# Start-up layer-norm Newton step moved from GpSimd to the Vector engine, and clip combining shifted later within the shared-FFN groups

A Trainium2 kernel in raw Bass, reviewed for correctness before it was run.

## The reference

~~~python
import numpy as np
import jax
import jax.numpy as jnp
def _softmax(x, axis=-1):
    return jax.nn.softmax(x, axis=axis)
def _gelu(x):
    return jax.nn.gelu(x, approximate=True)
def _silu(x):
    return jax.nn.silu(x)
def _sigmoid(x):
    return jax.nn.sigmoid(x)
def _layernorm(x, axis=-1, eps=1e-05):
    m = jnp.mean(x, axis=axis, keepdims=True)
    v = jnp.var(x, axis=axis, keepdims=True)
    return (x - m) / jnp.sqrt(v + eps)
def _scatter_add(tgt, idx, src, axis=0):
    return tgt.at[idx].add(src)
def _segment_sum(src, seg, n):
    return jax.ops.segment_sum(src, seg, n)
kernel_name = 'mk_audio_tower_d1_tok_audfeat1024_r4_31e672'
def setup_inputs(seed: int=0):
    np.random.seed(seed)
    _w = jnp.asarray
    def _rec_inputs():
        import jax
        import jax.numpy as jnp
        _rk = jax.random.key(seed)
        x = -0.000123307 + 1.00004 * jax.random.normal(jax.random.fold_in(_rk, 1), (32, 375, 80), jnp.float32)
        return x
    x = _rec_inputs()
    def _L0_tok_setup():
        import jax, jax.numpy as jnp
        import numpy as np
        NUM_FRAMES = 8
        STRIDE = 4
        BN_EPS = 1e-05
        key = jax.random.key(seed)
        ks = jax.random.split(key, 7)
        B, L, D = (32, 1024, 80)
        H1, H2 = (256, 256)
        x = jax.random.normal(ks[0], (B, L, D), dtype=jnp.float32)
        W1 = jax.random.normal(ks[1], (D * NUM_FRAMES, H1), dtype=jnp.float32) * (1.0 / np.sqrt(D * NUM_FRAMES))
        b1 = jax.random.normal(ks[2], (H1,), dtype=jnp.float32) * 0.01
        W2 = jax.random.normal(ks[3], (H1, H2), dtype=jnp.float32) * (1.0 / np.sqrt(H1))
        b2 = jax.random.normal(ks[4], (H2,), dtype=jnp.float32) * 0.01
        gamma = 1.0 + 0.1 * jax.random.normal(ks[5], (H2,), dtype=jnp.float32)
        beta = 0.1 * jax.random.normal(ks[6], (H2,), dtype=jnp.float32)
        return {'x': x, 'W1': W1, 'b1': b1, 'W2': W2, 'b2': b2, 'gamma': gamma, 'beta': beta}
    _L0_tok_all = _L0_tok_setup()
    _L0_tok_in = {k: v for k, v in _L0_tok_all.items() if k in ('W1', 'b1', 'W2', 'b2', 'gamma', 'beta')}
    del _L0_tok_all
    def _L0_attn_setup():
        import jax, jax.numpy as jnp
        import numpy as np
        B, S, D_IN = (2, 512, 256)
        H, D_HEAD = (16, 64)
        key = jax.random.key(seed)
        k1, k2, k3 = jax.random.split(key, 3)
        x = jax.random.normal(k1, (B, S, D_IN), dtype=jnp.float32)
        kernel = jax.random.normal(k2, (3, H, D_IN, D_HEAD), dtype=jnp.float32) * np.float32(np.sqrt(2.0 / D_IN))
        WO = jax.random.normal(k3, (1, H * D_HEAD, D_IN), dtype=jnp.float32) * np.float32(np.sqrt(2.0 / (H * D_HEAD)))
        return {'x': x, 'kernel': kernel, 'WO': WO}
    _L0_attn_all = _L0_attn_setup()
    _L0_attn_in = {k: v for k, v in _L0_attn_all.items() if k in ('kernel', 'WO')}
    del _L0_attn_all
    def _L0_ffn_setup():
        import jax, jax.numpy as jnp
        import numpy as np
        H, F, E_SHARED, E_ROUTED, K = (256, 1024, 1, 8, 2)
        def _expert(x, w_up, w_down):
            h = jax.nn.gelu(jnp.einsum('bsh,hf->bsf', x, w_up), approximate=False)
            return jnp.einsum('bsf,fh->bsh', h, w_down)
        key = jax.random.key(seed)
        ks = jax.random.split(key, 6)
        x = jax.random.normal(ks[0], (4, 512, H), dtype=jnp.float32)
        s = 0.02
        shared_up = jax.random.normal(ks[1], (E_SHARED, H, F), dtype=jnp.float32) * s
        shared_down = jax.random.normal(ks[2], (E_SHARED, F, H), dtype=jnp.float32) * s
        routed_up = jax.random.normal(ks[3], (E_ROUTED, H, F), dtype=jnp.float32) * s
        routed_down = jax.random.normal(ks[4], (E_ROUTED, F, H), dtype=jnp.float32) * s
        router_w = jax.random.normal(ks[5], (H, E_ROUTED), dtype=jnp.float32) * s
        return {'x': x, 'shared_up': shared_up, 'shared_down': shared_down, 'routed_up': routed_up, 'routed_down': routed_down, 'router_w': router_w}
    _L0_ffn_all = _L0_ffn_setup()
    _L0_ffn_in = {k: v for k, v in _L0_ffn_all.items() if k in ('shared_up', 'shared_down', 'routed_up', 'routed_down', 'router_w')}
    del _L0_ffn_all
    return {'x': x, 'L0_tok_W1': _L0_tok_in['W1'], 'L0_tok_b1': _L0_tok_in['b1'], 'L0_tok_W2': _L0_tok_in['W2'], 'L0_tok_b2': _L0_tok_in['b2'], 'L0_tok_gamma': _L0_tok_in['gamma'], 'L0_tok_beta': _L0_tok_in['beta'], 'L0_attn_kernel': _L0_attn_in['kernel'], 'L0_attn_WO': _L0_attn_in['WO'], 'L0_ffn_shared_up': _L0_ffn_in['shared_up'], 'L0_ffn_shared_down': _L0_ffn_in['shared_down'], 'L0_ffn_routed_up': _L0_ffn_in['routed_up'], 'L0_ffn_routed_down': _L0_ffn_in['routed_down'], 'L0_ffn_router_w': _L0_ffn_in['router_w']}
def reference(x, L0_tok_W1, L0_tok_b1, L0_tok_W2, L0_tok_b2, L0_tok_gamma, L0_tok_beta, L0_attn_kernel, L0_attn_WO, L0_ffn_shared_up, L0_ffn_shared_down, L0_ffn_routed_up, L0_ffn_routed_down, L0_ffn_router_w):
    import jax
    import jax.numpy as jnp
    def _L0_tok_ref(x, W1, b1, W2, b2, gamma, beta):
        import jax, jax.numpy as jnp
        import numpy as np
        NUM_FRAMES = 8
        STRIDE = 4
        BN_EPS = 1e-05
        B, L, D = x.shape
        remove_top = L - NUM_FRAMES
        if remove_top < 0:
            pad = -remove_top
        else:
            pad = STRIDE - remove_top % STRIDE
        xp = jnp.pad(x, ((0, 0), (0, pad), (0, 0)))
        Lp = L + pad
        num_slices = 1 + (Lp - NUM_FRAMES) // STRIDE
        idx = np.arange(num_slices)[:, None] * STRIDE + np.arange(NUM_FRAMES)[None, :]
        win = xp[:, idx, :].reshape(B, num_slices, NUM_FRAMES * D)
        h = jax.nn.relu(jnp.einsum('bsk,kh->bsh', win, W1) + b1)
        h = jax.nn.relu(jnp.einsum('bsk,kh->bsh', h, W2) + b2)
        mean = jnp.mean(h, axis=(0, 1))
        var = jnp.var(h, axis=(0, 1))
        out = (h - mean) * jax.lax.rsqrt(var + BN_EPS) * gamma + beta
        return out
    def _L0_attn_ref(x, kernel, WO):
        import jax, jax.numpy as jnp
        import numpy as np
        B, S, D_IN = (2, 512, 256)
        H, D_HEAD = (16, 64)
        b, s, _ = x.shape
        h, d = (kernel.shape[1], kernel.shape[3])
        q = jnp.einsum('bsm,hmd->bhsd', x, kernel[0])
        k = jnp.einsum('bsm,hmd->bhsd', x, kernel[1])
        v = jnp.einsum('bsm,hmd->bhsd', x, kernel[2])
        scale = jnp.float32(1.0 / (d * d * h))
        scores = jnp.einsum('bhsd,bhtd->bhst', q, k) * scale
        attn = jax.nn.softmax(scores, axis=-1)
        out = jnp.einsum('bhst,bhtd->bhsd', attn, v)
        out = jnp.transpose(out, (0, 2, 3, 1)).reshape(b, s, d * h)
        out = jnp.einsum('bsf,fm->bsm', out, WO[0])
        return out
    def _L0_ffn_ref(x, shared_up, shared_down, routed_up, routed_down, router_w):
        import jax, jax.numpy as jnp
        import numpy as np
        H, F, E_SHARED, E_ROUTED, K = (256, 1024, 1, 8, 2)
        def _expert(x, w_up, w_down):
            h = jax.nn.gelu(jnp.einsum('bsh,hf->bsf', x, w_up), approximate=False)
            return jnp.einsum('bsf,fh->bsh', h, w_down)
        shared_out = jnp.zeros_like(x)
        for i in range(E_SHARED):
            shared_out = shared_out + _expert(x, shared_up[i], shared_down[i])
        probs = jax.nn.softmax(jnp.einsum('bsh,he->bse', x, router_w), axis=-1)
        top_k_prob, top_k_idx = jax.lax.top_k(probs, K)
        onehot = jax.nn.one_hot(top_k_idx, E_ROUTED, dtype=x.dtype)
        gates = jnp.einsum('bsk,bske->bse', top_k_prob, onehot)
        routed_out = jnp.zeros_like(x)
        for e in range(E_ROUTED):
            y = _expert(x, routed_up[e], routed_down[e])
            routed_out = routed_out + gates[..., e:e + 1] * y
        return shared_out + routed_out + x
    h = _L0_tok_ref(x, L0_tok_W1, L0_tok_b1, L0_tok_W2, L0_tok_b2, L0_tok_gamma, L0_tok_beta)
    h = h + _L0_attn_ref(_layernorm(h, axis=-1), L0_attn_kernel, L0_attn_WO)
    h = h + _L0_ffn_ref(_layernorm(h, axis=-1), L0_ffn_shared_up, L0_ffn_shared_down, L0_ffn_routed_up, L0_ffn_routed_down, L0_ffn_router_w)
    return h
_drawn_inputs = setup_inputs
def setup_inputs(seed=0):
    import zlib
    import numpy as np
    out = dict(_drawn_inputs(seed))
    spreads = {}
    factors = {'L0_tok_b1': 4.562,
     'L0_tok_b2': 4.993,
     'L0_ffn_routed_up': 4.305,
     'L0_ffn_routed_down': 4.206,
     'L0_ffn_router_w': 4.758}
    for name, (base, spread) in spreads.items():
        noise = np.random.default_rng([zlib.crc32(name.encode()), seed]).standard_normal(out[name].shape)
        drawn = base * np.exp(spread * noise) if base else spread * noise
        out[name] = jnp.asarray(drawn.astype(out[name].dtype))
    for name, factor in factors.items():
        out[name] = (out[name] * factor).astype(out[name].dtype)
    return out
~~~

## The kernel before

This version passed the check below.

Parts that the change does not touch are left out, as marked.

~~~python
from contextlib import ExitStack
import concourse.bass as bass
from concourse import mybir
ALU = mybir.AluOpType
ACT = mybir.ActivationFunctionType
F32 = mybir.dt.float32
F32R = mybir.dt.float32r
I32 = mybir.dt.int32
U32 = mybir.dt.uint32
AX = mybir.AxisListType.X
P = 128
EPS = 1e-5
HI, LO = 0, 1
PASSES = ((HI, HI), (HI, LO), (LO, HI))
class Chain:
    def __init__(self, eng, sem, start=0):
        self.eng, self.sem, self.start, self.n = eng, sem, start, 0
    def then(self, ins):
        self.n += 1
        ins.then_inc(self.sem, 1)
        self.eng.wait_ge(self.sem, self.start + self.n)
def audio_tower_kernel(nc, x, W1, b1, W2, b2, gamma, beta, qkv_w, WO, sh_up, sh_down, rt_up, rt_down, router_w, out):
    B, L, D = x.shape
    STRIDE, FRAMES = 4, 8
    KF = STRIDE * D
    SL = 1 + (L + STRIDE - (L - FRAMES) % STRIDE - FRAMES) // STRIDE
    FG = SL + 1
    TP = 96
    GPITCH = TP + 2
    HD = W2.shape[1]
    MC = HD // P
    GB = 4
    NG = B // GB
    N = GB * TP
    NT = B * TP
    _, H, _, DH = qkv_w.shape
    NJ = H // 2
    SCALE = 1.0 / (DH * DH * H)
    F = sh_up.shape[2]
    FC = F // P
    E = rt_up.shape[0]
    ET = 256
    MAXT = -(-B * SL // ET)
    CAP = MAXT * ET
    KC = (112, 112, 96)
    KO = (0, 112, 224)
    ln_out = nc.dram_tensor("ln_out", (NG, P, 2, MC * N), F32).ap()
    slots = nc.dram_tensor("slots", (E * CAP, HD), F32).ap()
    base = nc.dram_tensor("base", (NG, TP, GB * HD), F32).ap()
    with ExitStack() as ctx:
        def sb(c, name, shape, dt=F32):
            return c.enter_context(nc.sbuf_tensor(name, shape, dt))
        def ps(c, name, shape, dt=F32):
            return c.enter_context(nc.psum_tensor(name, shape, dt))
        def sem(c, name):
            return c.enter_context(nc.semaphore(name))
# ... lines 57 to 70 left out
        with ExitStack() as c:
# ... lines 72 to 112 left out
            block = c.enter_context(nc.Block())
            def in_pairs(eng, step):
                with eng.Fori(0, NG // 2 - 1) as i:
                    step(i * 2, 0)
                    step(i * 2 + 1, 1)
# ... lines 118 to 255 left out
            def _(dve):
# ... lines 257 to 302 left out
                dve.wait_ge(vec_in, 64)
                chain.then(dve.tensor_tensor(bn_scale[:, :], bn_scale[:, :], gam[:, :], ALU.mult))
                chain.then(dve.tensor_tensor(bn_shift[:, :], mv[:, :, 0], bn_scale[:, :], ALU.mult))
                chain.then(dve.tensor_tensor(bn_shift[:, :], bet[:, :], bn_shift[:, :], ALU.subtract))
        x_rows = sb(ctx, "x_rows", [TP, GB, HD])
# ... lines 308 to 339 left out
        affine = sem(ctx, "affine")
        ln = [{k: sem(ctx, "ln%d_%s" % (i + 1, k)) for k in
               ("sq", "log", "root", "square", "scaled", "halved", "rstd", "out", "hi", "lo")} for i in range(2)]
        stored = sem(ctx, "stored")
        kept = sem(ctx, "kept")
# ... lines 345 to 359 left out
        with ExitStack() as c:
            NU = 2 * NJ
            VW = 2 * P
# ... lines 363 to 373 left out
            sq = [sb(c, "sq1", [P, MC, N]), sq2]
            var = [sb(c, "var1", [P, N]), var2]
            rstd = [sb(c, "rstd1", [P, N]), rstd2]
            zeros = sb(c, "zeros", [P, HD])
            s_ps = ps(c, "s_ps", [TP, 2, 512])
# ... lines 379 to 388 left out
            recip_done = sem(c, "recip_done")
            scaled = sem(c, "scaled")
            turned = sem(c, "p_turned")
            turned_out = sem(c, "p_turned_out")
# ... lines 393 to 405 left out
            def bank_of(tile):
                if tile[0] == "v" and tile[1].isdigit():
                    return int(tile[2]) % 2
                return 1 if tile[0] == "k" or tile in ("mean1", "mean2", "router", "logits", "rank") else 0
            SERIES = {"start": ["mean1", "var1", "q0", "k0"], "drain": ["mean2", "var2", "router", "xt0", "xt1", "logits", "rank"]}
            SERIES.update({kind: tiles(kind) for kind in ("first", "middle", "last")})
            def number(g, tile, back=0):
# ... lines 413 to 428 left out
                return before + size["last"] + series["drain"].index(tile) + 1
            def ge(eng, s, value):
                if not (isinstance(value, int) and value <= 0):
                    eng.wait_ge(s, value)
            def begin(pe, g, tile):
                ge(pe, taken[bank_of(tile)], number(g, tile) - 1)
            def mean_tile(pe, g, i, n):
                tile = "mean%d" % (i + 1)
                pe.wait_ge(*((affine, n + 1) if i == 0 else (h_added, n + 1)))
                begin(pe, g, tile)
                for m in range(MC):
                    ins = pe.matmul(pj_ps[:, 1, 0:N], mean_w[:, :], hT[:, m, gcols(n)], start=(m == 0), stop=(m == 1))
                ins.then_inc(filled[1], 1)
            def var_tile(pe, g, i, n):
                tile = "var%d" % (i + 1)
                pe.wait_ge(ln[i]["sq"], n + 1)
                begin(pe, g, tile)
                for m in range(MC):
                    ins = pe.matmul(pj_ps[:, 0, 0:N], mean_w[:, :], sq[i][:, m, :], start=(m == 0), stop=(m == 1))
                ins.then_inc(filled[0], 1)
            def router_tile(pe, g, n):
                pe.wait_ge(ln[1]["out"], n + 1)
                begin(pe, g, "router")
                for m in range(MC):
# ... lines 453 to 468 left out
            def rank_tile(pe, g, n):
# ... lines 470 to 480 left out
                ins.then_inc(filled[1], 1)
            def square(act, g, i, n):
                act.wait_ge(taken[1], number(g, "mean%d" % (i + 1)))
                ge(act, ln[i]["rstd"], n)
                act.activation(sq[i][:, :, :], dev[i][:, :, :], ACT.Square).then_inc(ln[i]["sq"], 1)
            def root(act, g, i, n):
                act.wait_ge(filled[0], number(g, "var%d" % (i + 1)))
                ge(act, ln[i]["scaled"], n)
                act.activation(var[i][:, :], pj_ps[:, 0, 0:N], ACT.Identity, bias=eps_c[:, :]).then_inc(taken[0], 1)
                act.wait_ge(taken[0], number(g, "var%d" % (i + 1)))
                ge(act, ln[i]["out"], n)
                act.activation(rstd[i][:, :], var[i][:, :], ACT.Ln).then_inc(ln[i]["log"], 1)
                act.wait_ge(ln[i]["log"], n + 1)
                act.activation(rstd[i][:, :], rstd[i][:, :], ACT.Exp, scale=-0.5).then_inc(ln[i]["root"], 1)
            def halve(act, i, n):
                act.wait_ge(ln[i]["scaled"], n + 1)
                t = sq[i][:, 0, :]
                act.activation(t, t, ACT.Identity, bias=half3_c[:, :], scale=-0.5).then_inc(ln[i]["halved"], 1)
            def hi(act, g, i, n):
                act.wait_ge(ln[i]["out"], n + 1)
                if i == 0:
                    for b in range(2):
                        if not (isinstance(g, int) and g < 0):
                            act.wait_ge(filled[b], number(g, "v3%d" % (2 + b)))
                    act.activation(xg[:, HI, :, :], dev[0][:, :, :], ACT.Copy).then_inc(ln[0]["hi"], 1)
                else:
                    ge(act, stored, n * 16)
                    act.activation(split2[:, HI, :, :], dev[1][:, :, :], ACT.Copy).then_inc(ln[1]["hi"], 1)
            def take_rows(act, g, r, n):
                act.wait_ge(filled[0], number(g, "xt%d" % r))
# ... lines 511 to 517 left out
            def deviation(dve, g, i, n):
                dve.wait_ge(filled[1], number(g, "mean%d" % (i + 1)))
                ge(dve, ln[i]["lo"], n)
                if i == 1:
                    ge(dve, kept, n)
# ... lines 523 to 527 left out
            def normalise(dve, i, n):
                dve.wait_ge(ln[i]["rstd"], n + 1)
                for m in range(MC):
                    ins = dve.tensor_tensor(dev[i][:, m, :], dev[i][:, m, :], rstd[i][:, :], ALU.mult)
                ins.then_inc(ln[i]["out"], 1)
            def lo(dve, i, n):
                dve.wait_ge(ln[i]["hi"], n + 1)
                to = (xg, split2)[i]
                dve.tensor_tensor(to[:, LO, :, :], dev[i][:, :, :], to[:, HI, :, :], ALU.subtract
                                  ).then_inc(ln[i]["lo"], 1)
            def take_router(dve, g):
                dve.wait_ge(filled[1], number(g, "router"))
                dve.tensor_copy(lgT[:, :], pj_ps[:, 1, 0:N]).then_inc(taken[1], 1)
            R_STEPS = 11
            R_AFTER = {"max": 1, "shift": 2, "recip": 3, "scale": 4, "top": 5, "index": 6, "expert": 7, "masks": 8,
                       "both": 9, "pick": 10, "slots": 11}
            wide = lambda a: a.unsqueeze(2).broadcast_to(small)
            def route(dve, n, step, at=None):
# ... lines 546 to 560 left out
                elif step == "scale":
                    done(dve.tensor_tensor(ex[:, :, :], ex[:, :, :], wide(row_sum[:, :]), ALU.mult))
                elif step == "top":
                    dve.sem_inc(probs_there, 1)
                    for b in range(GB):
                        ins = dve.max(out=tops[:, b, :], in_=ex[:, b, :])
                    done(ins)
                elif step == "index":
                    dve.tensor_copy(top_p[:, bass.ds(n * GB, GB), :], tops[:, :, 0:2])
                    for b in range(GB):
                        ins = dve.max_index(out=top_i[:, b, :], in_max=tops[:, b, :], in_values=ex[:, b, :])
                    done(ins)
                elif step == "expert":
                    done(dve.tensor_copy(idx[:, :, :], top_i[:, :, 0:2]))
                elif step == "masks":
                    every = numbers[:, :].unsqueeze(1).broadcast_to(small)
                    for k in range(2):
                        ins = dve.tensor_tensor(mask[:, k, :, :], idx[:, :, k:k + 1].broadcast_to(small), every, ALU.is_equal)
                    done(ins)
                elif step == "both":
                    dve.tensor_tensor(both[:, :, :], mask[:, 0, :, :], mask[:, 1, :, :], ALU.add).then_inc(masks_done, 1)
                elif step == "rank":
                    ranks = at[:, 0:GB * E].rearrange("p (b e) -> p b e", e=E)
                    done(dve.tensor_tensor(rank[:, :, :], ranks, next_row[:, :].unsqueeze(1).broadcast_to(small), ALU.add))
                elif step == "pick":
                    for k in range(2):
                        ins = dve.tensor_tensor(pick[:, k, :, :], mask[:, k, :, :], rank[:, :, :], ALU.mult)
                    done(ins)
                elif step == "slots":
                    dve.tensor_reduce(slot_f[:, :, :], pick[:, :, :, :], AX, ALU.add).then_inc(slots_known, 1)
                    ge(dve, scattered, n * (2 * GB * 16))
                    dve.wait_ge(slots_known, n + 1)
                    dve.tensor_copy(slot[:, :, bass.ds(n * GB, GB)], slot_f[:, :, :])
                    dve.tensor_copy(slot_now[:, :, :], slot_f[:, :, :]).then_inc(slots_set, 1)
            def take_ranks(dve, g, n):
                dve.wait_ge(filled[1], number(g, "rank"))
                route(dve, n, "rank", pj_ps[0:TP, 1, 0:(GB + 1) * E])
                dve.wait_ge(r_chain, n * R_STEPS + 10)
                dve.tensor_tensor(next_row[:, :], next_row[:, :], pj_ps[0:TP, 1, GB * E:(GB + 1) * E], ALU.add
                                  ).then_inc(taken[1], 1)
            def take_logits(dve, g, n):
                dve.wait_ge(filled[1], number(g, "logits"))
                route(dve, n, "copy", pj_ps[0:TP, 1, :].rearrange("p (b e) -> p b e", b=GB)[:, :, 0:E])
                dve.wait_ge(r_chain, n * R_STEPS + 1)
                dve.sem_inc(taken[1], 1)
            def newton(pool, i, n, step):
                t = sq[i][:, 0, :]
                if step == 0:
                    pool.wait_ge(ln[i]["root"], n + 1)
                    pool.tensor_tensor(t, rstd[i][:, :], rstd[i][:, :], ALU.mult).then_inc(ln[i]["square"], 1)
                    pool.wait_ge(ln[i]["square"], n + 1)
                    pool.tensor_tensor(t, t, var[i][:, :], ALU.mult).then_inc(ln[i]["scaled"], 1)
                else:
                    pool.wait_ge(ln[i]["halved"], n + 1)
                    pool.tensor_tensor(rstd[i][:, :], rstd[i][:, :], t, ALU.mult).then_inc(ln[i]["rstd"], 1)
            def keep(pool, n):
                pool.wait_ge(ln[1]["out"], n + 1)
                pool.tensor_tensor(hT[:, :, gcols(n)], hT[:, :, gcols(n)], dev[1][:, :, :], ALU.add).then_inc(kept, 1)
            def scatter(pool, n, i, rows_at):
                if i == 0:
                    pool.wait_ge(slots_set, n + 1)
                    pool.wait_ge(taken[0], rows_at)
                    pool.wait_ge(cleared, E * 16)
                    pool.sem_inc(sending, 1)
                b, k = divmod(i, 2)
                pool.indirect_dma_start(
                    out=slots, out_offset=bass.IndirectOffsetOnAxis(ap=slot_now[0:SL, k, b:b + 1], axis=0),
                    in_=x_rows[0:SL, b, :], in_offset=None).then_inc(scattered, 16)
            def load_split(sp, g):
                sp.dma_start(sx[:, :, :, :].rearrange("p s m n -> p s (m n)").bitcast(F32),
                             ln_out[bass.ds(g, 1)].rearrange("o p s n -> p (o s) n")).then_inc(sx_in, 16)
            def store_split(sp, n):
                sp.wait_ge(ln[1]["lo"], n + 1)
                sp.dma_start(ln_out[bass.ds(n, 1)].rearrange("o p s n -> p (o s) n"),
                             split2[:, :, :, :].rearrange("p s m n -> p s (m n)").bitcast(F32)).then_inc(stored, 16)
            def run(eng, start, group, drain):
                start()
                group(0, False, True)
                with eng.Fori(1, NG - 1) as g:
                    group(g, True, True)
                group(NG - 1, True, False)
                drain()
            @block.sync
            def _(sp):
                sp.wait_ge(ring_zero, 4)
                sp.dma_start(rw[:, :, 0:E], router_w.rearrange("(c p) e -> p c e", p=P)).then_inc(rw_in, 16)
                sp.dma_start(raw2[:, 0:2048].rearrange("p (c n) -> p c n", c=MC),
                             sh_up[0].rearrange("(c p) n -> p c n", p=P)).then_inc(raw2_in, 16)
                sp.dma_start(raw2[:, 2048:4096].rearrange("p (c n) -> p c n", c=FC),
                             sh_down[0].rearrange("(c p) n -> p c n", p=P)).then_inc(raw2_in, 16)
                for e in range(E):
                    sp.dma_start(slots[e * CAP:(e + 1) * CAP, :].rearrange("(a p) n -> p a n", p=P),
                                 zeros[:, :].unsqueeze(1).broadcast_to([P, CAP // P, HD])).then_inc(cleared, 16)
                with sp.Fori(0, NG - 1) as g:
                    store_split(sp, g)
                sp.wait_ge(cleared, E * 16)
# ... lines 657 to 659 left out
            def _(pe):
# ... lines 661 to 682 left out
                def scores(g, u):
                    j, half = divmod(u, 2)
                    if not half:
                        for t in range(2):
                            pe.wait_ge(taken[t], number(g, "qk"[t] + str(j), back=0 if j else 1))
                    ge(pe, shifted, g * NU + (u - 1))
                    for i in range(2):
# ... lines 690 to 693 left out
                def turn(g, u):
                    ge(pe, turned_out, g * NU + u)
                    pe.wait_ge(scaled, g * NU + (u + 1))
                    for i in range(4):
                        ins = pe.transpose(t_ps[:, i * TP:(i + 1) * TP], prob[:, u % 4, i, :], ident[0:TP, 0:TP])
# ... lines 699 to 724 left out
                def group(g, behind, ahead):
                    V = {0: "00 01", 1: "02 03", 3: "10 11", 5: "12 13", 7: "20 21", 9: "22 23", 11: "30 31", 12: "32 33"}
                    for s in range(NU):
# ... lines 728 to 736 left out
                        for lag, what in ((2, turn), (3, values)):
# ... lines 738 to 741 left out
                            if s == NU - 1 and lag == 2 and ahead:
                                pe.wait_ge(ln[0]["lo"], g + 2)
                                qk_tile(g, "q0")
                        if s in (13, 14):
# ... lines 746 to 769 left out
                def start():
# ... lines 771 to 773 left out
                    pe.wait_ge(tri_set, 2)
                    pe.wait_ge(ln[0]["lo"], 1)
                    qk_tile(-1, "q0")
                    qk_tile(-1, "k0")
# ... lines 778 to 788 left out
            def _(act):
# ... lines 790 to 823 left out
                def group(g, behind, ahead):
                    V = {0: "00", 1: "02", 3: "10", 5: "12", 7: "20", 9: "22", 11: "30", 12: "32"}
                    for s in range(NU):
                        if s == 6 and behind:
                            square(act, g, 1, g - 1)
                        if s == 7 and behind:
                            root(act, g, 1, g - 1)
                        if s % 2 == 0 and s // 2 + 1 < NJ:
                            take_q(g, s // 2 + 1, g)
# ... lines 833 to 845 left out
                        if ahead:
                            if s == 0:
                                normalise_batch(g + 1)
                            if s == 2:
                                square(act, g, 0, g + 1)
                            if s == 4:
                                root(act, g, 0, g + 1)
                            if s == 6:
                                halve(act, 0, g + 1)
# ... lines 855 to 872 left out
                def start():
                    normalise_batch(0)
                    square(act, -1, 0, 0)
                    root(act, -1, 0, 0)
                    halve(act, 0, 0)
                    hi(act, -1, 0, 0)
# ... lines 879 to 890 left out
            def _(dve):
# ... lines 892 to 919 left out
                def total(g, u):
                    dve.wait_ge(exp_done, g * NU + (u + 1))
                    ge(dve, scaled, g * NU + (u - 1))
                    dve.tensor_reduce(sm[:, u % 2, :], prob[:, u % 4, :, 0:SL], AX, ALU.add).then_inc(sum_done, 1)
                    dve.wait_ge(sum_done, g * NU + (u + 1))
                    dve.reciprocal(rc[:, u % 2, :], sm[:, u % 2, :]).then_inc(recip_done, 1)
                def take_o(g, u):
# ... lines 927 to 929 left out
                    for h in range(2):
                        rows = slice(h * DH, (h + 1) * DH)
                        clips = slice(2 * half, 2 * half + 2)
                        ins = dve.tensor_tensor(oT[rows, j % 2, LO, clips, :], o4[rows, :, h, :],
                                                oT[rows, j % 2, HI, clips, :], ALU.subtract)
                    ins.then_inc(o_lo, 1)
                def routing(s, place, n):
# ... lines 937 to 940 left out
                def group(g, behind, ahead):
                    V = {0: "01", 1: "03", 3: "11", 5: "13", 7: "21", 9: "23", 11: "31", 12: "33"}
# ... lines 943 to 956 left out
                        if s in V:
                            take_v(g, "v" + V[s])
                        if s >= 3:
                            take_o(g, s - 3)
                        elif behind:
                            take_o(g - 1, NU + s - 3)
                        if s == NU - 1 and behind:
                            take_ranks(dve, g, g - 1)
                        if s == NU - 1 and ahead:
                            take_k(g, 0, g + 1)
                        if s == 3 and behind:
                            add(g - 1)
                        if ahead:
                            if s == 1:
                                deviation(dve, g, 0, g + 1)
                            if s == 10:
                                normalise(dve, 0, g + 1)
                        if behind:
                            if s == 5:
                                deviation(dve, g, 1, g - 1)
                            if s == 9:
                                normalise(dve, 1, g - 1)
                            if s == 10:
                                lo(dve, 1, g - 1)
                                take_router(dve, g)
                            if s == 11:
                                take_logits(dve, g, g - 1)
                            routing(s, 2, g - 1)
                        if not ahead and s >= 14:
                            shared_lo(s - 14)
                def shared_lo(q):
                    dve.wait_ge(sh_hi, q + 1)
                    cols = slice(q * 1024, (q + 1) * 1024)
                    dve.tensor_tensor(wA[:, LO, cols], raw2[:, cols], wA[:, HI, cols], ALU.subtract)
                def start():
                    for e in range(E):
                        dve.memset(next_row[:, e:e + 1], float(e * CAP))
                        ins = dve.memset(numbers[:, e:e + 1], float(e))
                    ins.then_inc(numbers_set, 1)
                    dve.wait_ge(numbers_set, 1)
                    deviation(dve, -1, 0, 0)
                    normalise(dve, 0, 0)
                    lo(dve, 0, 0)
                    dve.wait_ge(ring_zero, 4)
                    take_k(-1, 0, 0)
                def drain():
                    g = NG - 1
                    total(g, NU - 1)
                    take_o(g, NU - 3)
                    shared_lo(2)
                    shared_lo(3)
                    take_o(g, NU - 2)
                    take_o(g, NU - 1)
                    add(g)
                run(dve, start, group, drain)
            @block.gpsimd
            def _(pool):
                def group(g, behind, ahead, scattering=True):
                    for u in range(NU):
                        pool.wait_ge(recip_done, g * NU + (u + 1))
                        p = prob[:, u % 4, :, 0:SL]
                        pool.tensor_tensor(p, p, rc[:, u % 2, :].unsqueeze(2).broadcast_to([TP, 4, SL]), ALU.mult
                                           ).then_inc(scaled, 1)
                        if ahead:
                            if u == 4:
                                newton(pool, 0, g + 1, 0)
                            if u == 8:
                                newton(pool, 0, g + 1, 1)
                        if behind:
                            if u == 6:
                                newton(pool, 1, g - 1, 0)
                            if u == 7:
                                newton(pool, 1, g - 1, 1)
                            if u == 10:
                                keep(pool, g - 1)
                        if scattering and u < 2 * GB:
                            scatter(pool, g - 2, u, number(g, "xt1", back=1))
                def start():
                    pool.memset(kB[:, :, :, :, :], 0.0).then_inc(ring_zero, 1)
                    pool.memset(prob[:, :, :, :], 0.0).then_inc(ring_zero, 1)
                    pool.memset(rw[:, :, :], 0.0).then_inc(ring_zero, 1)
                    pool.memset(zeros[:, :], 0.0).then_inc(ring_zero, 1)
                    pool.memset(before_w[:, :], 1.0).then_inc(ones_set, 1)
                    pool.memset(ones_w[:, :], 1.0).then_inc(tri_set, 1)
                    pool.wait_ge(ones_set, 1)
                    pool.affine_select(out=before_w[:, :], in_=before_w[:, :], compare_op=ALU.is_gt, fill=0.0, base=0,
                                       pattern=[[1, TP]], channel_multiplier=-1).then_inc(tri_set, 1)
                    newton(pool, 0, 0, 0)
                    newton(pool, 0, 0, 1)
                start()
                group(0, False, True, False)
                group(1, True, True, False)
                with pool.Fori(2, NG - 1) as g:
                    group(g, True, True)
                group(NG - 1, True, False)
        raw_sh.close()
        with ExitStack() as c:
            G1 = 3
            YR = 8
            raw = sb(c, "raw", [P, 4096])
            limits = sb(c, "limits", [1, MAXT - 1])
            over = sb(c, "over", [1, E, MAXT - 1])
            tiles_f = sb(c, "tiles_f", [1, 2, E])
            rows_in = sb(c, "rows_in", [P, 2, HD])
            rx = sb(c, "rx", [P, 2, MC, ET], F32R)
            act_f = sb(c, "act_f", [P, 2, N])
            act_s = sb(c, "act_s", [P, 2, FC, N], F32R)
            bg = sb(c, "bg", [P, MC, N])
            b_rows = sb(c, "b_rows", [TP, GB, HD])
            rows_out = sb(c, "rows_out", [P, 2, HD])
            fin = sb(c, "fin", [TP, YR, HD])
            up_ps = ps(c, "up_ps", [P, 4, 512])
            dn_ps = ps(c, "dn_ps", [P, MC, 512])
            tr_ps = pj_ps
            tiles_set = sem(c, "tiles_set")
            v_chain = sem(c, "t_chain")
            up_done = sem(c, "up_done")
            gelu_done = sem(c, "gelu_done")
            act_hi = sem(c, "act_hi")
            act_lo = sem(c, "act_lo")
            dn_done = sem(c, "dn_done")
            summed = sem(c, "summed")
            bt_done = sem(c, "bt_done")
            bt_out = sem(c, "bt_out")
            base_stored = sem(c, "base_stored")
            w0_in = sem(c, "w0_in")
            w0_hi = sem(c, "w0_hi")
            w0_lo = sem(c, "w0_lo")
            w_in = sem(c, "w_in")
            w_hi = sem(c, "w_hi")
# ... lines 1087 to 1106 left out
            LN, LG = NG - 1, NG
            def tiles_before(eng, e):
                return eng.value_load(tiles_i[0:1, 1, bass.ds(e, 1)], min_val=0, max_val=2 * B * SL // ET + E)
            def tiles_of(eng, e):
                return eng.value_load(tiles_i[0:1, 0, bass.ds(e, 1)], min_val=1, max_val=MAXT), tiles_before(eng, e)
            def first_row(e, t):
                return nc.s_assert_within(e * CAP + t * ET, 0, E * CAP - ET,
# ... lines 1114 to 1118 left out
            def _(pool):
                for i in range(2 * GB - 2):
                    scatter(pool, LN - 1, i, number(LN, "xt1"))
                newton(pool, 1, LN, 0)
                newton(pool, 1, LN, 1)
                for i in range(2 * GB - 2, 2 * GB):
                    scatter(pool, LN - 1, i, number(LN, "xt1"))
# ... lines 1126 to 1128 left out
                def fetch(n, par, up, down):
# ... lines 1130 to 1133 left out
                    if isinstance(n, int) and n == 1:
                        pool.wait_ge(dn_done, G1)
                    else:
                        pool.wait_ge(rdn_done, tiles_before(pool, n - 1))
                    for q in range(4):
# ... lines 1139 to 1169 left out
            def _(sp):
# ... lines 1171 to 1181 left out
                def store_out(g):
                    h = g % 2
                    sp.wait_ge(combined, (g + 1) * GB)
                    rows = fin[0:SL, h * GB:(h + 1) * GB, :] if g + 1 < NG else b_rows[0:SL, :, :]
                    sp.dma_start(out[g * GB:(g + 1) * GB].rearrange("b s n -> s b n"), rows).then_inc(out_done[h], 16)
                sp.dma_start(raw[:, 0:2048].rearrange("p (c n) -> p c n", c=MC),
# ... lines 1188 to 1216 left out
                for g in range(G1 + 1, NG):
# ... lines 1218 to 1229 left out
                    elif g == G1 + 3:
                        load_base(5)
                        store_out(4)
                    else:
                        load_base(6)
                        store_out(5)
# ... lines 1236 to 1242 left out
            def _(pe):
# ... lines 1244 to 1286 left out
                def tile(w, e, n0):
                    pe.wait_ge(w_split, e + 1)
                    pe.wait_ge(x_lo, n0 + 1)
                    for f in range(FC):
                        pe.wait_ge(rgelu_done, n0 * FC + (f - 3) if f >= 3 else n0 * FC)
                        k = 0
                        for m in range(MC):
# ... lines 1294 to 1357 left out
            def _(act):
# ... lines 1359 to 1373 left out
                def w0_part(q):
                    cols = slice(q * 1024, (q + 1) * 1024)
                    act.activation(wB[:, HI, cols], raw[:, cols], ACT.Copy).then_inc(w0_hi, 1)
                square(act, LG, 1, LN)
                gelus(0, range(0, 3))
                root(act, LG, 1, LN)
                gelus(0, range(3, 5))
                halve(act, 1, LN)
# ... lines 1382 to 1399 left out
                with act.Fori(0, E) as e:
                    n, t0 = tiles_of(act, e)
                    with act.Fori(0, n) as t:
                        n0 = t0 + t
                        for f in range(FC):
                            act.wait_ge(rup_done, n0 * FC + (f + 1))
                            act.wait_ge(ract_lo, n0 * FC + (f - 1) if f >= 1 else n0 * FC)
                            act.activation(act_f[:, f % 2, 0:ET], up_ps[:, f % 4, 0:ET], ACT.Gelu).then_inc(rgelu_done, 1)
                        take_x(n0 + 1)
# ... lines 1409 to 1421 left out
            def _(dve):
# ... lines 1423 to 1428 left out
                def add(g):
# ... lines 1430 to 1433 left out
                    ins.then_inc(summed, 1)
                def combine(b):
                    q, f = divmod(b, YR)
                    if b // GB == NG - 1:
                        dve.wait_ge(bt_out, (NG - 1) * 2 + (b % GB) // 2 + 1)
                        acc = b_rows[0:SL, b % GB, :]
                    else:
                        if f % GB == 0:
                            dve.wait_ge(base_in[f // GB], q * 16 + 16)
                        acc = fin[0:SL, f, :]
                    dve.wait_ge(gathered[f], q * 32 + 32)
                    for k, done in ((0, first), (1, combined)):
                        p = top_p[0:SL, b, k:k + 1]
                        dve.scalar_tensor_tensor(out=acc, in0=y_ring(f, k), scalar=p, in1=acc,
                                                 op0=ALU.mult, op1=ALU.add).then_inc(done, 1)
                        if k == 0:
                            dve.wait_ge(first, b + 1)
# ... lines 1451 to 1490 left out
                route(dve, LN, "index")
                route(dve, LN, "expert")
                splits(1, range(1, 2))
                route(dve, LN, "masks")
                route(dve, LN, "both")
                splits(1, range(2, 4))
                take_ranks(dve, LG, LN)
                route(dve, LN, "pick")
                route(dve, LN, "slots")
                splits(1, range(4, FC))
                count_tiles()
                add(1)
                w0_part(0)
                w0_part(1)
                splits(2)
                take_x(0)
                w0_part(2)
                w0_part(3)
                add(2)
                dve.wait_ge(tiles_set, 1)
                with dve.Fori(0, E) as e:
                    n, t0 = tiles_of(dve, e)
                    with dve.Fori(0, n) as t:
                        n0 = t0 + t
                        for f in range(FC):
                            dve.wait_ge(rgelu_done, n0 * FC + (f + 1))
                            if f == 0:
                                dve.wait_ge(rdn_done, n0)
                            dve.tensor_copy(act_s[:, HI, f, 0:ET], act_f[:, f % 2, 0:ET]).then_inc(ract_hi, 1)
                            dve.wait_ge(ract_hi, n0 * FC + (f + 1))
                            dve.tensor_tensor(act_s[:, LO, f, 0:ET], act_f[:, f % 2, 0:ET], act_s[:, HI, f, 0:ET],
                                              ALU.subtract).then_inc(ract_lo, 1)
                        take_x(n0 + 1)
                n, t0 = tiles_of(dve, E - 1)
                dve.wait_ge(rdn_done, t0 + n)
                splits(G1)
                add(G1)
                clips = {G1 + 1: range(0, 8), G1 + 2: range(8, 16), G1 + 3: range(16, 20), G1 + 4: range(20, 24)}
                for g in range(G1 + 1, NG):
                    for f in range(FC):
                        split(g, f)
                        for b in clips[g][f:f + 1]:
                            combine(b)
                    add(g)
                for b in range(24, B):
                    combine(b)
_INS = ["x", "L0_tok_W1", "L0_tok_b1", "L0_tok_W2", "L0_tok_b2", "L0_tok_gamma", "L0_tok_beta", "L0_attn_kernel",
        "L0_attn_WO", "L0_ffn_shared_up", "L0_ffn_shared_down", "L0_ffn_routed_up", "L0_ffn_routed_down",
        "L0_ffn_router_w"]
def kernel(**inputs):
    import numpy as np
    import concourse.bacc as bacc
    from concourse.bass_utils import run_bass_kernel_spmd
    nc = bacc.Bacc("TRN2", target_bir_lowering=False, num_devices=1)
    arrays, args = {}, []
    for name in _INS:
        a = np.ascontiguousarray(inputs[name])
        arrays[f"in_{name}"] = a
        args.append(nc.dram_tensor(f"in_{name}", a.shape, mybir.dt.from_np(a.dtype), kind="ExternalInput").ap())
    shape = (inputs["x"].shape[0], 93, inputs["L0_tok_W2"].shape[1])
    args.append(nc.dram_tensor("out_0", shape, F32, kind="ExternalOutput").ap())
    audio_tower_kernel(nc, *args)
    r = run_bass_kernel_spmd(nc, [arrays], core_ids=[0])
    return r.results[0]["out_0"]
~~~

## The change

The first group's rsqrt refinement has nothing to overlap with, so the version runs it on the Vector engine, which consumes the result next. This avoids one cross-engine hand-off and a slower engine at start-up; later groups keep the refinement on GpSimd. In the shared-FFN tail, each group's clip combines start three `split` steps later and the remainder run before `add(g)`. The gathered rows then have time to land, and the Vector engine feeds TensorE first.

~~~diff
--- before.py
+++ after.py
@@ -602,18 +602,18 @@
                 dve.wait_ge(filled[1], number(g, "logits"))
                 route(dve, n, "copy", pj_ps[0:TP, 1, :].rearrange("p (b e) -> p b e", b=GB)[:, :, 0:E])
                 dve.wait_ge(r_chain, n * R_STEPS + 1)
                 dve.sem_inc(taken[1], 1)
-            def newton(pool, i, n, step):
+            def newton(eng, i, n, step):
                 t = sq[i][:, 0, :]
                 if step == 0:
-                    pool.wait_ge(ln[i]["root"], n + 1)
-                    pool.tensor_tensor(t, rstd[i][:, :], rstd[i][:, :], ALU.mult).then_inc(ln[i]["square"], 1)
-                    pool.wait_ge(ln[i]["square"], n + 1)
-                    pool.tensor_tensor(t, t, var[i][:, :], ALU.mult).then_inc(ln[i]["scaled"], 1)
+                    eng.wait_ge(ln[i]["root"], n + 1)
+                    eng.tensor_tensor(t, rstd[i][:, :], rstd[i][:, :], ALU.mult).then_inc(ln[i]["square"], 1)
+                    eng.wait_ge(ln[i]["square"], n + 1)
+                    eng.tensor_tensor(t, t, var[i][:, :], ALU.mult).then_inc(ln[i]["scaled"], 1)
                 else:
-                    pool.wait_ge(ln[i]["halved"], n + 1)
-                    pool.tensor_tensor(rstd[i][:, :], rstd[i][:, :], t, ALU.mult).then_inc(ln[i]["rstd"], 1)
+                    eng.wait_ge(ln[i]["halved"], n + 1)
+                    eng.tensor_tensor(rstd[i][:, :], rstd[i][:, :], t, ALU.mult).then_inc(ln[i]["rstd"], 1)
             def keep(pool, n):
                 pool.wait_ge(ln[1]["out"], n + 1)
                 pool.tensor_tensor(hT[:, :, gcols(n)], hT[:, :, gcols(n)], dev[1][:, :, :], ALU.add).then_inc(kept, 1)
             def scatter(pool, n, i, rows_at):
@@ -994,8 +994,10 @@
                         ins = dve.memset(numbers[:, e:e + 1], float(e))
                     ins.then_inc(numbers_set, 1)
                     dve.wait_ge(numbers_set, 1)
                     deviation(dve, -1, 0, 0)
+                    newton(dve, 0, 0, 0)
+                    newton(dve, 0, 0, 1)
                     normalise(dve, 0, 0)
                     lo(dve, 0, 0)
                     dve.wait_ge(ring_zero, 4)
                     take_k(-1, 0, 0)
@@ -1040,10 +1042,8 @@
                     pool.memset(ones_w[:, :], 1.0).then_inc(tri_set, 1)
                     pool.wait_ge(ones_set, 1)
                     pool.affine_select(out=before_w[:, :], in_=before_w[:, :], compare_op=ALU.is_gt, fill=0.0, base=0,
                                        pattern=[[1, TP]], channel_multiplier=-1).then_inc(tri_set, 1)
-                    newton(pool, 0, 0, 0)
-                    newton(pool, 0, 0, 1)
                 start()
                 group(0, False, True, False)
                 group(1, True, True, False)
                 with pool.Fori(2, NG - 1) as g:
@@ -1528,10 +1528,12 @@
                 clips = {G1 + 1: range(0, 8), G1 + 2: range(8, 16), G1 + 3: range(16, 20), G1 + 4: range(20, 24)}
                 for g in range(G1 + 1, NG):
                     for f in range(FC):
                         split(g, f)
-                        for b in clips[g][f:f + 1]:
+                        for b in clips[g][f - 3:f - 2] if f >= 3 else ():
                             combine(b)
+                    for b in clips[g][FC - 3:]:
+                        combine(b)
                     add(g)
                 for b in range(24, B):
                     combine(b)
 _INS = ["x", "L0_tok_W1", "L0_tok_b1", "L0_tok_W2", "L0_tok_b2", "L0_tok_gamma", "L0_tok_beta", "L0_attn_kernel",
~~~

## The check

The check is the build for the chip, then a run in the instruction-level simulator with its race detector on. The run must end, and the outputs must be finite and agree with the reference within bounds. The ways it can end:

A. it passes
B. a data race: two accesses to the same memory (SBUF, PSUM or DRAM) that nothing orders, a PSUM bank conflict among them
C. a semaphore race: a wait that different increments can meet, or an increment or clear that is not ordered with a wait and can change what the wait sees
D. deadlock or hang: instructions wait on each other for ever, whether the build finds the cycle, the simulator stops, or the run times out
E. NaN or inf turns up in an output or on the way
F. wrong values: finite, but they differ from the reference by more than the check allows
G. a read of memory that was never written or still holds another tile's data, or an access out of bounds
H. the build refuses the kernel: no space, an operand or instruction that the hardware rules do not allow, or a check of the builder such as low-precision accumulation
I. the chip stops the program with an error

## The review, before the run

**Newton at start, data.** DVE now runs `deviation`, `newton` steps 0 and 1, `normalise`, `lo`.
- Step 0 waits `ln[0]["root"] >= 1`. ACT raises that after the Exp into `rstd`, and ACT itself waited on `taken[0]` after writing `var`, so both inputs are complete.
- `t = sq[0][:, 0, :]` was read by PE's var matmul. `filled[0]`, then ACT `root`, then DVE orders that read before the write.
- The Trainium skill's VectorE page ("DVE Perf Modes") says the drain does not make a same-engine read-after-write safe. The code waits `square` before `t * var`, `halved` before `rstd * t`, and `rstd` before `normalise`, so each dependency has its semaphore.
- All operands start at partition 0, are fp32 and in SBUF, and are legal on DVE.

**Cycle.** ACT's start order is square, root, halve, hi. Square needs `taken[1]` for mean1, which comes before newton on DVE. Halve needs `scaled` from DVE step 0, and step 1 needs `halved`. DVE was already blocked on `rstd` at this point, so no other engine loses work it waits for.

**Semaphores with two incrementers.** `square`, `scaled` and `rstd` get increment 1 from DVE and later ones from Pool.
- Pool's n=1 step 0 waits `root >= 2`.
- ACT reaches that only after `ge(act, ln[i]["rstd"], 1)` in `square` and `ge(act, ln[i]["scaled"], 1)` plus `ge(act, ln[i]["out"], 1)` in `root`.
- Therefore all three DVE increments, and every DVE wait on them, precede Pool's first increment. No wait can be met by the wrong one, and totals are unchanged.
- Reuse of `var`, `rstd` and `sq` at n=1 is guarded by the same three waits.

**Ordering that Pool's newton might have supplied.** Pool now enters `group(0)` directly after `affine_select`.
- DVE waits `ring_zero` 4 before `take_k`. Scores wait for k0's `taken[1]`, so ACT's writes to `prob` and Pool's scaling after `recip_done` stay behind the memset.
- SP waits `ring_zero` 4 before using `rw` and `zeros`.
- PE waits `tri_set` 2. Nothing shown depended on `scaled` for the memsets.

**Combine coverage.** FC = 8.
- For eight clips, f=3..7 gives indices 0..4 and `clips[g][5:]` gives 5, 6, 7.
- For four clips, f=3..6 gives 0..3, and both f=7 and the tail are empty.
- Order stays 0..31, each clip once, so `first >= b + 1`, `combined`, `gathered[f]` at q*32+32 and `base_in` at q*16+16 keep their meaning. The conditional expression parses as intended.

**Combine deadlock.** This deserves the least trust, because much of SP, PE and ACT is left out. Later combines can only relax DVE's own waits. The danger is another engine that waits on `combined` and holds up a `split` of the same group.
- Combined 4 now follows split(4,6) instead of split(4,3). Combined 8 still precedes `add(4)`. Combined 20 and 24 move from f=3 to f=6 of groups 6 and 7.
- The waiters are SP's `store_out`, the `load_base` behind it, and by the ring's design Pool's refill of a y slot.
- Once split(g,0) is possible, `sx` for g is loaded whole. The remaining splits need PE up tiles, gelus and earlier down results.
- ACT's copy into `b_rows` should need the previous group's base store. The visible order stores base 5 before `load_base(5); store_out(4)` can proceed, so that store does not sit behind the current group's `combined`.
- If PE runs ahead to the next group's up tile while SP is held in `store_out`, DVE still reaches its last combine. That needs the current group's up tiles, not its down result.

**Reuse.** `fin` halves are reloaded after `out_done` and y slots after `combined`. The diff leaves these guards alone.

**Numerics.** The products are the same fp32 products, so only the engine differs.

A 0.93, B 0.015, C 0.015, D 0.025, E 0.002, F 0.006, G 0.003, H 0.003, I 0.001

Forecast: A

## The result

The version passed the check.

## Which parts matter

Each of these was run through the same check:

- the change without its part at lines 606 to 615 (from `def newton(pool, i, n, step):`) of the kernel before: passed the check
- the change without its part at lines 998 to 998 (from `normalise(dve, 0, 0)`) of the kernel before: deadlocked ("DeadlockException: Deadlock detected! / simulate(): machine quiescent with 22 timeline(s) still parked — deadlock: /   core 0 I-2750: parked on SemWait { wait: SyncWait { sync_type: semaphore, id: 136, ant_name: Some("ln1_scaled"), wait_mode: sem_ge_imm, wait_value: Some(1), wait_reg: None }, receive_overhead_ns: 8 }")
- the change without its part at lines 1044 to 1045 (from `newton(pool, 0, 0, 0)`) of the kernel before: failed with a data race ("RaceCondition: Single-core race (core 0) / WRITE(sq1) without proper synchronization with prior op WRITE(sq1) which is DVE instruction #151, but this WRITE is only synchronized with DVE instructions through #150. / Prior Instruction I-3562 : DVE TensorTensor wait:S[ln1_root]>=1 out=[dt.float32@sq1_set:[[768, 128], [1, 384]]] in=[dt.float32@rstd1_set:[[384, 128], [1, 384]], dt.float32@rstd1_set:[[384, 128], [1, 384]]] op=AluOpType.mult  update:S[ln1_square]++1")

## Why

The move holds because layer-norm 0 of group 0 runs its Newton step exactly once, and the neighbouring waits count that one pass whichever engine performs it.

**The step must exist.** In ACT's `start()`, `halve(act, 0, 0)` comes after `root(act, -1, 0, 0)`. It waits `ln[i]["scaled"], n + 1`, which is `ln1_scaled >= 1`. With the two new DVE calls left out, and the Pool calls still removed, the run deadlocked on that semaphore and value.

The first remaining raiser in the visible code is `newton(pool, 0, g + 1, 0)` at `u == 4` of Pool's `group(0)`. It waits `root >= 2`. The second increment of `root` comes from `root(act, g, 0, g + 1)` in ACT's `group(0)`, later in ACT's code than the parked `halve`. So ACT waits for that Pool call, and the call waits for an ACT instruction behind the parked one. The message names no engine. `halve` is read from code order as ACT's first such wait.

**The step must not run twice.** With the Pool calls kept beside the DVE ones, the race detector reported two unordered writes of `sq1`. The prior one is a DVE multiply of `rstd1` by itself that waits `ln1_root >= 1` and raises `ln1_square`. This is the first multiply of step 0 on DVE. Both engines' n=0 passes would start from the same `root >= 1`, and nothing orders one against the other. The message does not name the engine of the second write.

**Two raisers of one semaphore.** `square`, `scaled` and `rstd` get their first increment from DVE and later ones from Pool. Pool's n=1 step waits `root >= 2`. Before that increment ACT passes `ge(act, ln[i]["rstd"], n)` in `square`, and `ge(act, ln[i]["scaled"], n)` and `ge(act, ln[i]["out"], n)` in `root`, all with n=1. DVE's Newton step and `normalise` for group 0 are then complete. Pool's increments cannot meet DVE's waits of that first pass, and `rstd`, `var` and `sq` are not rewritten under a reader. For n=1 the `out` wait in `root` repeats one that ACT has already passed: `hi(act, -1, 0, 0)` in `start()` waits for the first `out`, so Ln would stay behind `normalise` even without it (not run).

**Order on DVE.** The calls stand between `deviation` and `normalise`. If they came after `normalise`, DVE would wait for `rstd >= 1`, whose first increment comes from its own later code (not run).

**The renamed parameter.** `newton(pool, ...)` with `dve` passed in its place behaves the same. The run without the renaming passed.

**Combines.** FC is 8. For eight clips, f=3..7 takes indices 0..4 and `clips[g][FC - 3:]` takes 5, 6 and 7. For four clips, f=3..6 takes all four and the tail is empty. A tail starting at `FC - 2` would drop index 5, and `dve.wait_ge(first, b + 1)` at b=6 would ask for 7 when only 6 had been raised (not run).

**Not settled.** No run isolates the combine shift. That no other engine needs an earlier `combined` is shown only by the runs that passed, since much of SP, PE and ACT is left out. Whether either move saves time is not shown. By the code, the start-up move removes one cross-engine hand-off, `rstd` from Pool to DVE; `root`, `scaled` and `halved` still cross engines.

## On a chip

The Trainium skill's VectorE page ("DVE Perf Modes") says consecutive DVE instructions are not safe for a read-after-write without a semaphore; the code waits `square`, `halved` and `rstd`, so that hazard is covered in the moved step. Whether the chip's timing matches the simulator's, whether DVE and GpSimd round these products alike, and whether the version is faster rest on nothing shown.

## The review in hindsight

The forecast was right. The deciding step was the count on the shared semaphores: "Pool's n=1 step 0 waits `root >= 2`", followed by the three ACT waits that put all of DVE's increments before Pool's first one. That closes both the semaphore race and the reuse of `sq`, `var` and `rstd`.

The runs with a part left out fit the review's chain. It lists that "Halve needs `scaled` from DVE step 0", and `ln1_scaled >= 1` is where the version without the DVE calls parks.

The review also asked what Pool's removed wait might have ordered by accident, and closed it with `ring_zero`, `tri_set` and `recip_done`. The combine counts were worked out correctly. Its deadlock argument there leans on expected behaviour of lines left out ("by the ring's design", "should need"). It said so and gave that place the least trust. The pass agrees with it, but no run tests that argument alone.

## What to carry to other kernels

When a step that raises semaphores moves from one engine to another, check that exactly one engine still performs it: here the version with none deadlocked and the version with both raced. Where the first trip's increment comes from one engine and later ones from another, find the wait that keeps the second engine's first increment behind all of the first engine's. If the step now runs on the engine that consumes its result, keep its semaphore waits, since on VectorE program order alone does not make a read-after-write safe.
